# A change to a kernel

A Trainium2 kernel in Tile for eight cores. Each change is traced through the code before it is run; then its result is given, and at the end why.

## The inputs

From the reference program:

~~~python
kernel_name = 'mk_seq_preln_d1_jaxref_r8_8239ca'
~~~

The reference program's inputs, by name, type and shape, before any split over the cores:

~~~text
L0_attn_x: bfloat16 [4, 1024, 128]
L0_attn_wq: bfloat16 [1, 128, 128]
L0_attn_wk: bfloat16 [1, 128, 128]
L0_attn_wv: bfloat16 [1, 128, 128]
L0_attn_wo: bfloat16 [1, 128, 128]
L0_ffn_gate_weight: bfloat16 [8, 128]
L0_ffn_W1: bfloat16 [8, 128, 512]
L0_ffn_b1: bfloat16 [8, 512]
L0_ffn_W2: bfloat16 [8, 512, 128]
L0_ffn_b2: bfloat16 [8, 128]
L0_ffn_Ws1: bfloat16 [128, 512]
L0_ffn_bs1: bfloat16 [512]
L0_ffn_Ws2: bfloat16 [512, 128]
L0_ffn_bs2: bfloat16 [128]
~~~

## The kernel

This version passes the check below.

~~~python
import numpy as np
import ml_dtypes
import concourse.bass as bass
import concourse.tile as tile
from concourse import bass_isa, mybir
from concourse.libnrt import PhysicalAddress, logical_to_physical_core_id
from concourse.replica_groups import get_dma_mask_from_physical
BF = mybir.dt.bfloat16
F32 = mybir.dt.float32
F16 = mybir.dt.float16
ALU = mybir.AluOpType
ACTF = mybir.ActivationFunctionType
AX = mybir.AxisListType
ET = mybir.EngineType
RADD = bass_isa.ReduceOp.add
T, D, F, E = 1024, 128, 512, 8
NT = 4
TOPK = 8192.0
NEG = -1.0e30
GRID = (-0.4, 0.1, 0.4, 0.6, 0.75, 0.9, 1.05, 1.3, 1.8, 2.6)
OFFS = (-0.25, -0.045, -0.012, 0.012, 0.045, 0.25)
TILES = ((0, 3), (1, 2))
def input_shard_spec():
    return {"L0_attn_x": (("core_a", "core_b"), None, None)}
def _consts():
    half = D // 2
    pos = np.arange(T, dtype=np.float32)[:, None]
    fr = np.power(np.float32(10000.0), -np.arange(half, dtype=np.float32) / half)[None, :]
    rad = (pos * fr).astype(np.float32)
    order = np.arange(T).reshape(4, 128, 2).transpose(0, 2, 1).reshape(-1)
    c = np.cos(rad).T[:, order]
    s = np.sin(rad).T[:, order]
    trig = np.concatenate([c, c, s, s], 0).reshape(2, 128, T).transpose(1, 0, 2)
    per_h = []
    p = np.arange(128)
    for h in range(2):
        m = [np.where(2 * p[None, :] + b <= 2 * p[:, None] + h, 0.0, NEG) for b in range(2)]
        per_h.append(np.concatenate([m[0], m[1], m[0].T, m[1].T], 1))
    fold = np.eye(128)
    fold[127, :] = -1.0
    fold[127, 127] = 0.0
    bf = ml_dtypes.bfloat16
    return np.concatenate([np.eye(128), fold], 1).astype(bf), np.ascontiguousarray(trig).astype(bf), np.stack(per_h).astype(bf)
def kernel(tc: tile.TileContext, ins: dict, outs: list) -> None:
    nc = tc.nc
    out = outs[0]
    x = ins["L0_attn_x"]
    eye_np, trig_np, perh_np = _consts()
    eye_d = nc.inline_tensor(eye_np, name="c_eye")
    trig_d = nc.inline_tensor(trig_np, name="c_trig")
    perh_d = nc.inline_tensor(perh_np, name="c_perh")
    from contextlib import ExitStack
    with ExitStack() as st:
        P = st.enter_context(tc.sbuf_pool(name="sb", bufs=1))
        PA = st.enter_context(tc.psum_pool(name="psA", bufs=2))
        PB = st.enter_context(tc.psum_pool(name="psB", bufs=4))
        st.enter_context(tc.manual_schedule(engines={ET.PE, ET.Activation, ET.DVE, ET.Pool, ET.SP}))
        def sb(shape, dt, name):
            return P.tile(shape, dt, name=name)
        def psA(dt=F32):
            return PA.tile([128, 1024 if dt == F32 else 2048], dt, name="pa", tag="pa")
        def psB(dt=F32):
            return PB.tile([128, 512 if dt == F32 else 1024], dt, name="pb", tag="pb")
        nc.scalar.preload_act_table_set("natural_log_exp_and_others")
        xk = sb([128, 8, D], BF, "xk")
        xv = x[0, :, :].rearrange("(j p b) d -> p j (b d)", p=128, b=2)
        nc.sync.dma_start(out=xk[:, 0:4, :].rearrange("p (j b) d -> p j (b d)", b=2), in_=xv[:, 0:2, :])
        nc.scalar.dma_start(out=xk[:, 4:8, :].rearrange("p (j b) d -> p j (b d)", b=2), in_=xv[:, 2:4, :])
        cst = sb([128, 256], BF, "cst")
        nc.gpsimd.dma_start(out=cst[:], in_=eye_d[:, :])
        eye = cst[:, 0:128]
        foldm = cst[:, 128:256]
        w4 = sb([128, 4, D], BF, "w4")
        nc.sync.dma_start(out=w4[:, 1, :], in_=ins["L0_attn_wk"][0, :, :])
        nc.scalar.dma_start(out=w4[:, 0, :], in_=ins["L0_attn_wq"][0, :, :])
        nc.gpsimd.dma_start(out=w4[:, 2, :], in_=ins["L0_attn_wv"][0, :, :])
        nc.gpsimd.dma_start(out=w4[:, 3, :], in_=ins["L0_attn_wo"][0, :, :])
        trig = sb([128, 2, T], BF, "trig")
        nc.sync.dma_start(out=trig[:], in_=trig_d[:, :, :])
        h_sp = nc.sync.partition_id() % 2
        perh = sb([128, 512], BF, "perh")
        nc.sync.dma_start(out=perh[:], in_=perh_d[bass.ds(h_sp, 1), :, :].rearrange("o p f -> p (o f)"))
        gw8 = sb([8, D], BF, "gw8")
        nc.gpsimd.dma_start(out=gw8[:], in_=ins["L0_ffn_gate_weight"][:, :])
        b2s = sb([8, D], BF, "b2s")
        nc.gpsimd.dma_start(out=b2s[:], in_=ins["L0_ffn_b2"][:, :])
        bs2s = sb([1, D], BF, "bs2s")
        nc.gpsimd.dma_start(out=bs2s[:], in_=ins["L0_ffn_bs2"][:].unsqueeze(0))
        W1 = sb([128, 9, F], BF, "W1")
        W1f = sb([128, 9, F], BF, "W1f")
        W2 = sb([128, 9, 4, D], BF, "W2")
        nc.gpsimd.dma_start(out=W1f[127:128, 0:8, :], in_=ins["L0_ffn_b1"][:, :].unsqueeze(0))
        nc.gpsimd.dma_start(out=W1f[127:128, 8, :], in_=ins["L0_ffn_bs1"][:].unsqueeze(0))
        nc.sync.dma_start(out=W1[:, 8, :], in_=ins["L0_ffn_Ws1"][:, :])
        for a in range(0, 8, 4):
            nc.sync.dma_start(out=W1[:, a:a + 4, :], in_=ins["L0_ffn_W1"][a:a + 4, :, :].rearrange("e d f -> d e f"))
        nc.sync.dma_start(out=W2[:, 8, :, :], in_=ins["L0_ffn_Ws2"][:, :].rearrange("(c p) d -> p c d", p=128))
        for a in range(0, 8, 4):
            nc.sync.dma_start(out=W2[:, a:a + 4, :, :].rearrange("p e c d -> p (e c) d"),
                              in_=ins["L0_ffn_W2"][a:a + 4, :, :].rearrange("e (c p) d -> p (e c) d", p=128))
        zz = sb([128, 512], BF, "zz")
        nc.vector.memset(zz[:], 0.0)
        epst = sb([128, 1], F32, "epst")
        nc.vector.memset(epst[:], 1e-5)
        h_dv = nc.vector.partition_id() % 2
        ones = sb([128, 128], BF, "ones")
        nc.vector.memset(ones[:], 1.0)
        arw = sb([128, 8], F32, "arw")
        nc.gpsimd.memset(arw[:], 1.0)
        V = sb([128, 8, 132], BF, "V")
        nc.vector.memset(V[:, :, 128:129], 1.0)
        xnF = sb([128, 2, 256], BF, "xnF")
        nc.gpsimd.memset(xnF[:], 1.0)
        frac = sb([128, 9], F32, "frac")
        for i in range(9):
            nc.gpsimd.memset(frac[:, i:i + 1], i / 8.0)
        NO, NG = len(OFFS), len(GRID)
        idx = sb([128, NO + 1], F32, "idx")
        for i in range(NO + 1):
            nc.gpsimd.memset(idx[:, i:i + 1], float(i))
        Lt = sb([128, NO + 2], F32, "Lt")
        Wt = sb([128, NO + 1], F32, "Wt")
        nc.gpsimd.memset(Lt[:, 0:1], -0.125)
        nc.gpsimd.memset(Lt[:, NO + 1:NO + 2], 0.375)
        gridc = sb([128, NG], F32, "gridc")
        gridw = sb([128, NG - 1], F32, "gridw")
        offs = sb([128, NO], F32, "offs")
        for i in range(NG):
            nc.gpsimd.memset(gridc[:, i:i + 1], GRID[i])
        for i in range(NG - 1):
            nc.gpsimd.memset(gridw[:, i:i + 1], GRID[i + 1] - GRID[i])
        for i in range(NO):
            nc.gpsimd.memset(offs[:, i:i + 1], GRID[0] + OFFS[i])
        ident16 = sb([128, 128], F16, "ident16")
        nc.gpsimd.tensor_copy(ident16[:], eye[:])
        nc.gpsimd.partition_all_reduce(arw[:], arw[:], 128, RADD)
        recv = sb([128, 4, NT, 2, D], BF, "recv")
        nc.gpsimd.memset(recv[:], 0.0)
        S = sb([128, 256], F16, "S")
        h_pe = nc.tensor.partition_id() % 2
        def warm(n):
            pw = psB()
            for i in range(n):
                nc.tensor.matmul(pw[:], zz[:, 0:128], zz[:], start=True, stop=True)
        warm(8)
        wqr = sb([128, 2, D], BF, "wqr")
        wvT = sb([128, 128], BF, "wvT")
        wvo = sb([128, 128], BF, "wvo")
        st1 = sb([128, 8, 6], F32, "st1")
        mv1 = sb([128, 8, 2], F32, "mv1")
        ln1 = sb([128, 8], F32, "ln1")
        rs1 = sb([128, 8], F32, "rs1")
        nb1 = sb([128, 4], F32, "nb1")
        xn = sb([128, 8, D], BF, "xn")
        xnT = sb([128, T], BF, "xnT")
        kT = sb([128, T], BF, "kT")
        qT = sb([128, NT, 128], BF, "qT")
        kr = sb([128, 1024], BF, "kr")
        tA = sb([128, 1024], BF, "tA")
        tB = sb([128, 1024], BF, "tB")
        tAq = sb([128, 512], BF, "tAq")
        tBq = sb([128, 512], BF, "tBq")
        xkv = xk[:].rearrange("p (j b) d -> p j b d", b=2)
        def bns(t):
            nc.vector.bn_stats(st1[:, t, :], xk[:, t, :])
        def bna(t):
            nc.vector.bn_aggr(mv1[:, t, :], st1[:, t, :])
        def rstd(c):
            sl = slice(4 * c, 4 * c + 4)
            nc.scalar.activation(ln1[:, sl], mv1[:, sl, 1], ACTF.Ln, bias=epst[:])
            nc.scalar.activation(rs1[:, sl], ln1[:, sl], ACTF.Exp, scale=-0.5)
        def norm_dve(t):
            nc.vector.tensor_scalar(xn[:, t, :], xk[:, t, :], mv1[:, t, 0:1], rs1[:, t:t + 1], ALU.subtract, ALU.mult)
        def norm_act(t):
            nc.scalar.activation(xn[:, t, :], xk[:, t, :], ACTF.Identity, bias=nb1[:, t:t + 1], scale=rs1[:, t:t + 1])
        v3 = lambda ap: ap.rearrange("p (j q) -> p j q", q=128)
        def own(ap, hreg):
            v = ap.rearrange("p (j hh q) -> p hh j q", hh=2, q=128)[:, bass.ds(hreg, 1), :, :]
            return v.rearrange("p o j q -> p (o j) q")
        def trn(c):
            ptx = psB(BF)
            for t in (4 * c, 4 * c + 2, 4 * c + 1, 4 * c + 3):
                nc.tensor.transpose(ptx[:, (t % 4) * 128:(t % 4 + 1) * 128], xn[:, t, :], eye[:])
            nc.scalar.copy(xnT[:, c * 512:c * 512 + 512], ptx[:, 0:512])
        pks, pqs, pvs = {}, {}, {}
        def wrot(i):
            nc.scalar.activation(wqr[:, i, 0:64], w4[:, i, 64:128], ACTF.Copy, scale=-1.0)
            nc.scalar.copy(wqr[:, i, 64:128], w4[:, i, 0:64])
        kq = sb([128, 1024], BF, "kq")
        qq = sb([128, 512], BF, "qq")
        def kmm(c):
            cs = slice(c * 512, c * 512 + 512)
            pk = pks[c] = psA()
            nc.tensor.matmul(pk[:, 512:1024], wqr[:, 1, :], xnT[:, cs], start=True, stop=True)
            nc.tensor.matmul(pk[:, 0:512], w4[:, 1, :], xnT[:, cs], start=True, stop=True)
            if c == 0:
                nc.scalar.copy(kr[:, cs], pk[:, 512:1024])
            else:
                nc.scalar.copy(kq[:], pk[:])
        def qmm(c):
            cs = slice(c * 512, c * 512 + 512)
            pq = pqs[c] = psB()
            nc.tensor.matmul(v3(pq[:, 0:256]), w4[:, 0, :], own(xnT[:, cs], h_pe), start=True, stop=True)
            nc.tensor.matmul(v3(pq[:, 256:512]), wqr[:, 0, :], own(xnT[:, cs], h_pe), start=True, stop=True)
            if c == 1:
                nc.scalar.copy(qq[:], pq[:])
        def vmm(c):
            pvv = psB()
            for b in range(4):
                nc.tensor.matmul(pvv[:, b * 128:(b + 1) * 128], xnT[:, (4 * c + b) * 128:(4 * c + b + 1) * 128], wvo[:], start=True, stop=True)
            nc.scalar.copy(V[:, 4 * c:4 * c + 4, 0:128], pvv[:].rearrange("p (b m) -> p b m", m=128))
        def krope(c):
            cs = slice(c * 512, c * 512 + 512)
            k0, k1 = (pks[0][:, 0:512], kr[:, cs]) if c == 0 else (kq[:, 0:512], kq[:, 512:1024])
            nc.vector.tensor_tensor(tA[:, cs], k0, trig[:, 0, cs], ALU.mult)
            nc.vector.tensor_tensor(tB[:, cs], k1, trig[:, 1, cs], ALU.mult)
            nc.vector.tensor_tensor(kT[:, cs], tA[:, cs], tB[:, cs], ALU.add)
        def qrope(c):
            cs = slice(c * 512, c * 512 + 512)
            qs = slice(c * 256, c * 256 + 256)
            pq = pqs[0] if c == 0 else qq
            nc.vector.tensor_tensor(v3(tAq[:, qs]), v3(pq[:, 0:256]), own(trig[:, 0, cs], h_dv), ALU.mult)
            nc.vector.tensor_tensor(v3(tBq[:, qs]), v3(pq[:, 256:512]), own(trig[:, 1, cs], h_dv), ALU.mult)
            nc.vector.tensor_tensor(qT[:, 2 * c:2 * c + 2, :].rearrange("p j q -> p (j q)"), tAq[:, qs], tBq[:, qs], ALU.add)
        def wfold(e, on_act=True):
            pfo = psB()
            nc.tensor.matmul(pfo[:], foldm[:], W1[:, e, :], start=True, stop=True)
            if on_act:
                nc.scalar.copy(W1f[0:127, e, :], pfo[0:127, :])
            else:
                nc.vector.tensor_copy(W1f[0:127, e, :], pfo[0:127, :])
        gwT = sb([128, 8], BF, "gwT")
        nmax = sb([128, NT], F32, "nmax")
        dg = sb([128, NT, 128], BF, "dg")
        x2 = sb([128, NT, D], F32, "x2")
        rc = sb([128, NT], F32, "rc")
        st2 = sb([128, NT, 6], F32, "st2")
        mv2 = sb([128, NT, 2], F32, "mv2")
        ve2 = sb([128, NT], F32, "ve2")
        rs2 = sb([128, NT], F32, "rs2")
        xn2 = sb([128, NT, D], BF, "xn2")
        PT = sb([128, NT, 1024], BF, "PT")
        xn2T = sb([128, 2, 256], BF, "xn2T")
        mx = sb([128, NT], F32, "mx")
        th = sb([128, NT, 8], F32, "th")
        num = sb([128, NT, 8], F32, "num")
        ex = sb([128, NT, 8], F32, "ex")
        sm = sb([128, NT], F32, "sm")
        sc = sb([128, NT, 8], F32, "sc")
        s16 = sb([128, NT, 8], F16, "s16")
        sps, tps, pvt = {}, {}, {}
        pos = {j: 2 * hf + i for hf in range(2) for i, j in enumerate(TILES[hf])}
        def smm(j):
            n = 256 * (j + 1)
            s_ps = sps[j] = psA() if j >= 2 else psB()
            for k0 in range(0, n, 512):
                k1 = min(n, k0 + 512)
                nc.tensor.matmul(s_ps[:, k0:k1], qT[:, j, :], kT[:, k0:k1], start=True, stop=k1 != n)
            nc.tensor.matmul(s_ps[:, n - 256:n], eye[:], perh[:, 0:256], start=False, stop=True)
        def smax(j):
            n = 256 * (j + 1)
            nc.vector.tensor_reduce(nmax[:, j:j + 1], sps[j][:, 0:n], AX.X, ALU.max, negate=True)
            nc.vector.tensor_scalar(dg[:, j, :], eye[:], nmax[:, j:j + 1], None, ALU.mult)
        def tmm(j):
            nb = 2 * (j + 1)
            t_ps = tps[j] = psA() if j >= 2 else psB()
            for kb in range(nb):
                o = t_ps[:, kb * 128:(kb + 1) * 128]
                nc.tensor.matmul(o, kT[:, kb * 128:(kb + 1) * 128], qT[:, j, :], start=True, stop=False)
                if kb >= nb - 2:
                    i = kb - (nb - 2)
                    nc.tensor.matmul(o, eye[:], perh[:, 256 + i * 128:256 + (i + 1) * 128], start=False, stop=False)
                nc.tensor.matmul(o, ones[:], dg[:, j, :], start=False, stop=True)
        def pexp(j):
            n = 256 * (j + 1)
            nc.scalar.activation(PT[:, j, 0:n], tps[j][:, 0:n], ACTF.Exp, scale=1.0 / 128.0)
        def pvmm(j):
            nb = 2 * (j + 1)
            hf, i = divmod(pos[j], 2)
            if hf not in pvt:
                pvt[hf] = psB()
            pv = pvt[hf]
            for kb in range(nb):
                nc.tensor.matmul(pv[:, i * 256:i * 256 + 129], PT[:, j, kb * 128:(kb + 1) * 128], V[:, kb, 0:129], start=(kb == 0), stop=(kb == nb - 1))
        def resid_a(j):
            hf, i = divmod(pos[j], 2)
            pv = pvt[hf]
            s = pos[j]
            nc.vector.reciprocal(rc[:, s:s + 1], pv[:, i * 256 + 128:i * 256 + 129])
            nc.vector.scalar_tensor_tensor(x2[:, s, :], pv[:, i * 256:i * 256 + 128], rc[:, s:s + 1], xkv[:, j, bass.ds(h_dv, 1), :].rearrange("p o d -> p (o d)"), ALU.mult, ALU.add)
        def resid_b(j):
            s = pos[j]
            nc.vector.bn_stats(st2[:, s, :], x2[:, s, :])
            nc.vector.bn_aggr(mv2[:, s, :], st2[:, s, :])
        def rstd2(hf):
            js = slice(2 * hf, 2 * hf + 2)
            nc.scalar.activation(ve2[:, js], mv2[:, js, 1], ACTF.Ln, bias=epst[:])
            nc.scalar.activation(rs2[:, js], ve2[:, js], ACTF.Exp, scale=-0.5)
        def norm2(hf):
            for s in (2 * hf, 2 * hf + 1):
                nc.vector.tensor_scalar(xn2[:, s, :], x2[:, s, :], mv2[:, s, 0:1], rs2[:, s:s + 1], ALU.subtract, ALU.mult)
        ptns, lgs = {}, {}
        def trn2(hf):
            ptn = ptns[hf] = psB(BF)
            for i in range(2):
                nc.tensor.transpose(ptn[:, i * 128:(i + 1) * 128], xn2[:, 2 * hf + i, :], eye[:])
            if hf == 0:
                nc.scalar.copy(xn2T[:, hf, :], ptn[:, 0:256])
                nc.scalar.copy(xnF[0:127, hf, :], ptn[0:127, 0:256])
            else:
                nc.vector.tensor_copy(xn2T[:, hf, :], ptn[:, 0:256])
        def logit(hf):
            lg = lgs[hf] = psB()
            for i in range(2):
                nc.tensor.matmul(lg[:, i * 8:i * 8 + 8], xn2T[:, hf, i * 128:(i + 1) * 128], gwT[:], start=True, stop=True)
        def lmax(hf):
            nc.vector.tensor_reduce(mx[:, 2 * hf:2 * hf + 2], lgs[hf][:, 0:16].rearrange("p (i e) -> p i e", e=8), AX.X, ALU.max, negate=True)
        def ltanh(hf):
            for i in range(2):
                s = 2 * hf + i
                nc.scalar.activation(th[:, s, :], lgs[hf][:, i * 8:i * 8 + 8], ACTF.Tanh, bias=mx[:, s:s + 1])
        def score(hf):
            ss = slice(2 * hf, 2 * hf + 2)
            f = lambda t: t[:, ss, :].rearrange("p j e -> p (j e)")
            nc.vector.tensor_scalar(f(num), f(th), -1.0, 1.0, ALU.mult, ALU.add)
            nc.vector.reciprocal(f(num), f(num))
            for s in (2 * hf, 2 * hf + 1):
                nc.vector.scalar_tensor_tensor(ex[:, s, :], th[:, s, :], 1.0, num[:, s, :], ALU.add, ALU.mult, accum_out=sm[:, s:s + 1])
            nc.vector.reciprocal(sm[:, ss], sm[:, ss])
            for s in (2 * hf, 2 * hf + 1):
                nc.vector.tensor_scalar(s16[:, s, :], ex[:, s, :], sm[:, s:s + 1], -0.125, ALU.mult, ALU.add)
        def score_f32(hf):
            for s in (2 * hf, 2 * hf + 1):
                nc.vector.tensor_scalar(sc[:, s, :], ex[:, s, :], sm[:, s:s + 1], None, ALU.mult)
        mad = sb([128, 1], F32, "mad")
        madt = sb([128, 1], F32, "madt")
        mads = sb([128, 16], F16, "mads")
        gt = sb([128, NG], F32, "gt")
        def mad_a():
            nc.vector.tensor_scalar(mads[:], s16[:, 0:2, :].rearrange("p j e -> p (j e)"), 1e-6, None, ALU.max, ALU.add, accum_out=mad[:])
            nc.gpsimd.partition_all_reduce(madt[:], mad[:], 128, RADD)
        def mad_b():
            nc.vector.tensor_scalar(madt[:], madt[:], 2.0 / 2048.0, None, ALU.mult)
            nc.vector.tensor_scalar(gt[:], gridc[:], madt[:], None, ALU.mult)
        bns(0)
        bns(1)
        bna(0)
        bns(2)
        bna(1)
        bns(3)
        bna(2)
        bna(3)
        rstd(0)
        wrot(1)
        bns(4)
        bns(5)
        nc.vector.scalar_tensor_tensor(nb1[:], mv1[:, 0:4, 0], -1.0, rs1[:, 0:4], ALU.mult, ALU.mult)
        norm_dve(0)
        norm_act(1)
        norm_dve(2)
        norm_act(3)
        bna(4)
        bns(6)
        bna(5)
        bns(7)
        bna(6)
        bna(7)
        pt = psB(BF)
        nc.tensor.transpose(pt[:, 0:128], w4[:, 2, :], eye[:])
        nc.scalar.copy(wvT[:], pt[:, 0:128])
        trn(0)
        warm(2)
        rstd(1)
        wrot(0)
        kmm(0)
        for t in range(4, 8):
            norm_dve(t)
        krope(0)
        pvo = psB()
        nc.tensor.matmul(pvo[:, 0:128], wvT[:], w4[:, 3, :], start=True, stop=True)
        nc.scalar.copy(wvo[:], pvo[:, 0:128])
        wfold(8)
        trn(1)
        qmm(0)
        qrope(0)
        vmm(0)
        kmm(1)
        qmm(1)
        vmm(1)
        smm(0)
        smm(1)
        wfold(0)
        wfold(1)
        hts = [sb([128, 4, 256], BF, f"h{i}") for i in range(18)]
        order = [(e, hf) for hf in range(2) for e in [8] + list(range(8))]
        rest = []
        def mm1(u, split=False):
            e, hf = order[u]
            pm = psA()
            for c in range(4):
                nc.tensor.matmul(pm[:, c * 256:(c + 1) * 256], W1f[:, e, c * 128:(c + 1) * 128], xnF[:, hf, :], start=True, stop=True)
            hv = hts[u][:].rearrange("p c t -> p (c t)")
            if split:
                nc.scalar.activation(hv[:, 0:512], pm[:, 0:512], ACTF.Gelu_apprx_tanh)
                rest.append((hv[:, 512:1024], pm[:, 512:1024]))
            else:
                nc.scalar.activation(hv, pm[:], ACTF.Gelu_apprx_tanh)
        def gelu_rest():
            for o, i in rest:
                nc.scalar.activation(o, i, ACTF.Gelu_apprx_tanh)
        krope(1)
        qrope(1)
        smax(0)
        smm(3)
        smm(2)
        wfold(2)
        smax(1)
        tmm(0)
        pexp(0)
        tmm(1)
        pexp(1)
        wfold(3)
        smax(3)
        pvmm(0)
        pvmm(1)
        tmm(3)
        pexp(3)
        wfold(4)
        smax(2)
        wfold(5)
        resid_a(0)
        resid_b(0)
        resid_a(1)
        tmm(2)
        pexp(2)
        resid_b(1)
        pgw = psB(BF)
        nc.tensor.transpose(pgw[:, 0:8], gw8[:], eye[0:8, 0:8])
        nc.scalar.activation(gwT[:], pgw[:, 0:8], ACTF.Copy, scale=0.5)
        pvmm(3)
        wfold(6)
        pvmm(2)
        resid_a(3)
        resid_b(3)
        resid_a(2)
        rstd2(0)
        wfold(7)
        resid_b(2)
        norm2(0)
        rstd2(1)
        nc.scalar.preload_act_table_set("gelu_apprx_tanh_and_others")
        trn2(0)
        logit(0)
        norm2(1)
        lmax(0)
        ltanh(0)
        mm1(0, split=True)
        trn2(1)
        logit(1)
        lmax(1)
        ltanh(1)
        score(0)
        mad_a()
        gelu_rest()
        nc.scalar.copy(xnF[0:127, 1, :], ptns[1][0:127, 0:256])
        mm1(1)
        score(1)
        mad_b()
        ys = {}
        def mm2(u):
            e, hf = order[u]
            if e == 8 or e % 2 == 0:
                ys[u] = psB()
            else:
                ys[u] = ys[u - 1]
            o = 256 if e % 2 == 1 else 0
            for i in range(2):
                for c in range(4):
                    nc.tensor.matmul(ys[u][:, o + i * 128:o + (i + 1) * 128], hts[u][:, c, i * 128:(i + 1) * 128], W2[:, e, c, :], start=(c == 0), stop=(c == 3))
        def step(u):
            mm2(u)
            if u + 2 < 18:
                mm1(u + 2)
        pst = psB(F16)
        sf16 = s16[:].rearrange("p j e -> p (j e)")
        for i in range(2):
            nc.tensor.transpose(pst[0:16, i * 128:(i + 1) * 128], sf16[:, i * 16:(i + 1) * 16], ident16[:])
        sS = sb([16, 256], F16, "sS")
        nc.vector.tensor_copy(sS[:], pst[0:16, 0:256])
        scf = sc[:].rearrange("p j e -> p (j e)")
        with tc.collective(replica_groups=[list(range(8))], shared_outs=[S[:], recv[:]], sems=4) as cc:
            ssem, osemA, osemB, osemC = cc.sems
            osem = {0: osemA, 1: osemA, 2: osemB, 3: osemC}
            inc = cc.remote_dma_broadcast_einops(S[:], sS[:], remote_sem=ssem, repeat="R p c -> S (R p) c")
            acc = sb([128, NT, D], F32, "acc")
            ysb = sb([128, NT, D, 8], BF, "ysb")
            yg = sb([128, NT, D, 8], BF, "yg")
            g = sb([128, NT, 8], BF, "g")
            def shared(u):
                hf = order[u][1]
                nc.vector.tensor_tensor(acc[:, 2 * hf:2 * hf + 2, :], x2[:, 2 * hf:2 * hf + 2, :], ys[u][:, 0:256].rearrange("p (j d) -> p j d", d=D), ALU.add)
            def yin(u, n):
                return ys[u][:, 0:256 * n].rearrange("p (e j d) -> p e j d", j=2, d=D)
            def yout(t, u, n):
                e, hf = order[u]
                return t[:, 2 * hf:2 * hf + 2, :, e:e + n].rearrange("p j d e -> p e j d")
            def evac_dve(u):
                for n in range(2):
                    e, hf = order[u + n]
                    nc.vector.tensor_copy(ysb[:, 2 * hf:2 * hf + 2, :, e], ys[u][:, 256 * n:256 * n + 256].rearrange("p (j d) -> p j d", d=D))
            def evac_act(u):
                for n in range(2):
                    e, hf = order[u + n]
                    nc.scalar.copy(ysb[:, 2 * hf:2 * hf + 2, :, e], ys[u][:, 256 * n:256 * n + 256].rearrange("p (j d) -> p j d", d=D))
            def egate(u):
                e, hf = order[u]
                o = 256 if e % 2 == 1 else 0
                nc.vector.tensor_tensor(yg[:, 2 * hf:2 * hf + 2, :, e], ys[u][:, o:o + 256].rearrange("p (j d) -> p j d", d=D),
                                        g[:, 2 * hf:2 * hf + 2, e:e + 1].to_broadcast([128, 2, D]), ALU.mult)
            def late(s, e0, e1):
                nc.vector.tensor_tensor(yg[:, s, :, e0:e1], ysb[:, s, :, e0:e1], g[:, s, e0:e1].unsqueeze(1).to_broadcast([128, D, e1 - e0]), ALU.mult)
            gT = sb([8, NT * 128], BF, "gT")
            pfs = {}
            def total_mm(s, es):
                pfs[s] = psB()
                o = pfs[s][:, 0:128]
                nc.tensor.matmul(o, gT[:, s * 128:(s + 1) * 128], b2s[:], start=True, stop=False)
                nc.tensor.matmul(o, ones[0:1, 0:128], bs2s[:], start=False, stop=False)
                for e in es:
                    nc.tensor.matmul(o, eye[:], yg[:, s, :, e], start=False, stop=(e == es[-1]))
            def total(s):
                j = TILES[s // 2][s % 2]
                nc.vector.tensor_tensor(recv[:, 0, j, 0, :], pfs[s][:, 0:128], acc[:, s, :], ALU.add)
            def partial(s):
                nc.vector.tensor_tensor(acc[:, s, :], pfs[s][:, 0:128], acc[:, s, :], ALU.add)
            def finish(s):
                j = TILES[s // 2][s % 2]
                nc.vector.scalar_tensor_tensor(recv[:, 0, j, 0, :], ys[17][:, 256 + (s % 2) * 128:256 + (s % 2) * 128 + 128], gl[:, s:s + 1], acc[:, s, :], ALU.mult, ALU.add)
            def send(ss):
                for arm in tc.SwitchCoreId([ET.Pool], n=128):
                    rank = arm.logical % 8
                    tgt = logical_to_physical_core_id(arm.logical - rank, 0, trn_type="TRN2")
                    if rank != 0:
                        mask = get_dma_mask_from_physical(arm.pa.phys, tgt)
                        pa = PhysicalAddress.from_phys(tgt)
                        for s in ss:
                            j = TILES[s // 2][s % 2]
                            cc.remote_dma(recv[:, rank // 2, j, rank % 2, :], recv[:, 0, j, 0, :], remote_sem=osem[s], pid=pa.pnc, routing_id=pa.rid, dma_engine_mask=mask)
                    else:
                        n = 0
                        for r in range(1, 8):
                            src = logical_to_physical_core_id(arm.logical + r, 0, trn_type="TRN2")
                            n += bin(get_dma_mask_from_physical(src, tgt)).count("1")
                        for q in dict.fromkeys(osem[s].name if False else id(osem[s]) for s in ss):
                            mine = [s for s in ss if id(osem[s]) == q]
                            cc.wait_inc(osem[mine[0]], len(mine) * n, acquire=[recv[:, b, TILES[s // 2][s % 2], :, :] for s in mine for b in range(4)])
            def store(s, eng):
                j = TILES[s // 2][s % 2]
                eng.dma_start(out=out[:, j * 256:(j + 1) * 256, :].rearrange("b (p hh) d -> p b (hh d)", hh=2), in_=recv[:, :, j, :, :].rearrange("p b h d -> p b (h d)"))
            scr = [sb([128, 256], F16, f"scr{i}") for i in range(10)]
            def count(src, m, thr_ap, n, tag):
                cnt = sb([128, n], F32, f"cnt{tag}")
                tot = sb([128, n], F32, f"tot{tag}")
                for i in range(n):
                    nc.vector.tensor_scalar(scr[i][:, 0:m], src, thr_ap[:, i:i + 1], None, ALU.is_ge, ALU.add, accum_out=cnt[:, i:i + 1])
                nc.gpsimd.partition_all_reduce(tot[:], cnt[:], 128, RADD)
                return tot
            def crossing(tot, n, target, tag):
                den = sb([128, n], F32, f"den{tag}")
                fr = sb([128, n], F32, f"fr{tag}")
                nc.vector.scalar_tensor_tensor(den[:], tot[:, 0:n], 1e-3, tot[:, 1:n + 1], ALU.add, ALU.subtract)
                nc.vector.reciprocal(den[:], den[:])
                nc.vector.scalar_tensor_tensor(fr[:], tot[:, 0:n], -target, den[:], ALU.add, ALU.mult)
                nc.vector.tensor_scalar(fr[:], fr[:], 0.0, 1.0, ALU.max, ALU.min)
                return fr
            step(0)
            tot = count(sf16, 32, gt, NG, "l")
            shared(0)
            step(1)
            step(2)
            fr = crossing(tot, NG - 1, TOPK / 8, "l")
            est = sb([128, 1], F32, "est")
            nc.vector.scalar_tensor_tensor(fr[:], fr[:], 1.0, gridw[:], ALU.mult, ALU.mult, accum_out=est[:])
            nc.vector.tensor_scalar(Lt[:, 1:NO + 1], offs[:], est[:], madt[:], ALU.add, ALU.mult)
            nc.vector.tensor_tensor(Wt[:], Lt[:, 1:NO + 2], Lt[:, 0:NO + 1], ALU.subtract)
            score_f32(0)
            score_f32(1)
            evac_dve(1)
            step(3)
            cc.wait_inc(ssem, inc, acquire=[S[:]])
            tot = count(S[:], 256, Lt[:, 1:NO + 1], NO, "a")
            step(4)
            evac_act(3)
            step(5)
            nge = sb([128, 1], F32, "nge")
            ga = sb([128, NO + 1], F32, "ga")
            oa = sb([128, NO + 1], F32, "oa")
            lo = sb([128, 1], F32, "lo")
            w = sb([128, 1], F32, "w")
            nc.vector.tensor_scalar(ga[:, 0:NO], tot[:], TOPK, None, ALU.is_ge, ALU.add, accum_out=nge[:])
            nc.vector.scalar_tensor_tensor(oa[:], idx[:], nge[:], Wt[:], ALU.is_equal, ALU.mult, accum_out=w[:])
            nc.vector.scalar_tensor_tensor(ga[:], idx[:], nge[:], Lt[:, 0:NO + 1], ALU.is_equal, ALU.mult, accum_out=lo[:])
            t9 = sb([128, 9], F32, "t9")
            nc.vector.scalar_tensor_tensor(t9[:], frac[:], w[:], lo[:].to_broadcast([128, 9]), ALU.mult, ALU.add)
            tot = count(S[:], 256, t9, 9, "b")
            step(6)
            evac_act(5)
            step(7)
            step(8)
            evac_act(7)
            step(9)
            shared(9)
            step(10)
            step(11)
            evac_act(10)
            w8 = sb([128, 1], F32, "w8")
            fsum = sb([128, 1], F32, "fsum")
            tau = sb([128, 1], F32, "tau")
            nc.vector.tensor_scalar(w8[:], w[:], 0.125, None, ALU.mult)
            fr = crossing(tot, 8, TOPK, "b")
            nc.vector.tensor_reduce(fsum[:], fr[:], AX.X, ALU.add)
            nc.vector.scalar_tensor_tensor(tau[:], fsum[:], w8[:], lo[:], ALU.mult, ALU.add)
            nc.vector.scalar_tensor_tensor(g[:].rearrange("p j e -> p (j e)"), sf16, tau[:], scf, ALU.is_ge, ALU.mult)
            gl = sb([128, NT], F32, "gl")
            nc.vector.tensor_copy(gl[:], g[:, :, 7])
            late(0, 0, 8)
            late(1, 0, 8)
            step(12)
            step(13)
            egate(12)
            egate(13)
            pgt = psB(BF)
            for j in range(NT):
                nc.tensor.transpose(pgt[0:8, j * 128:(j + 1) * 128], g[:, j, :], eye[:])
            nc.vector.tensor_copy(gT[:], pgt[0:8, 0:512])
            late(2, 0, 2)
            late(3, 0, 2)
            step(14)
            egate(14)
            total_mm(0, list(range(8)))
            total_mm(1, list(range(8)))
            total(0)
            total(1)
            send([0, 1])
            store(0, nc.sync)
            store(1, nc.sync)
            step(15)
            egate(15)
            step(16)
            egate(16)
            mm2(17)
            total_mm(2, list(range(7)))
            total_mm(3, list(range(7)))
            partial(2)
            finish(2)
            partial(3)
            finish(3)
            send([2, 3])
            store(2, nc.sync)
            store(3, nc.scalar)
~~~

## The check

Each version is built for the chip and then run in the instruction-level simulator with its race detector on. The run must end, and the outputs must be finite and agree with the reference within bounds. A version can fail by a data race, a semaphore race, a deadlock, NaN or inf, wrong values, a read of memory that it has not written, or a refusal by the build. The simulator fills memory that was never written with NaN and refuses most reads of bytes that still belong to an earlier tile. Tile gives a tile its slot at its first write; tiles of one tag take their slots in the order in which the code first writes them, while other ready work may be reordered; a deadlock over slots is found when the kernel is built.

## Change 1, to the kernel above

~~~diff
--- before.py
+++ after.py
@@ -126,11 +126,11 @@
         gridw = sb([128, NG - 1], F32, "gridw")
         offs = sb([128, NO], F32, "offs")
         for i in range(NG):
-            nc.gpsimd.memset(gridc[:, i:i + 1], GRID[i])
+            nc.gpsimd.memset(gridc[:, i:i + 1], (GRID[i]) * 2.0 / 4096.0)
         for i in range(NG - 1):
-            nc.gpsimd.memset(gridw[:, i:i + 1], GRID[i + 1] - GRID[i])
+            nc.gpsimd.memset(gridw[:, i:i + 1], (GRID[i + 1] - GRID[i]) * 2.0 / 4096.0)
         for i in range(NO):
-            nc.gpsimd.memset(offs[:, i:i + 1], GRID[0] + OFFS[i])
+            nc.gpsimd.memset(offs[:, i:i + 1], (GRID[0] + OFFS[i]) * 2.0 / 4096.0)
         ident16 = sb([128, 128], F16, "ident16")
         nc.gpsimd.tensor_copy(ident16[:], eye[:])
         nc.gpsimd.partition_all_reduce(arw[:], arw[:], 128, RADD)
@@ -257,9 +257,12 @@
                 k1 = min(n, k0 + 512)
                 nc.tensor.matmul(s_ps[:, k0:k1], qT[:, j, :], kT[:, k0:k1], start=True, stop=k1 != n)
             nc.tensor.matmul(s_ps[:, n - 256:n], eye[:], perh[:, 0:256], start=False, stop=True)
-        def smax(j):
+        def smax(j, d=True):
             n = 256 * (j + 1)
             nc.vector.tensor_reduce(nmax[:, j:j + 1], sps[j][:, 0:n], AX.X, ALU.max, negate=True)
+            if d:
+                diag(j)
+        def diag(j):
             nc.vector.tensor_scalar(dg[:, j, :], eye[:], nmax[:, j:j + 1], None, ALU.mult)
         def tmm(j):
             nb = 2 * (j + 1)
@@ -304,44 +307,23 @@
             ptn = ptns[hf] = psB(BF)
             for i in range(2):
                 nc.tensor.transpose(ptn[:, i * 128:(i + 1) * 128], xn2[:, 2 * hf + i, :], eye[:])
-            if hf == 0:
-                nc.scalar.copy(xn2T[:, hf, :], ptn[:, 0:256])
-                nc.scalar.copy(xnF[0:127, hf, :], ptn[0:127, 0:256])
-            else:
-                nc.vector.tensor_copy(xn2T[:, hf, :], ptn[:, 0:256])
+        lg = None
         def logit(hf):
-            lg = lgs[hf] = psB()
-            for i in range(2):
-                nc.tensor.matmul(lg[:, i * 8:i * 8 + 8], xn2T[:, hf, i * 128:(i + 1) * 128], gwT[:], start=True, stop=True)
-        def lmax(hf):
-            nc.vector.tensor_reduce(mx[:, 2 * hf:2 * hf + 2], lgs[hf][:, 0:16].rearrange("p (i e) -> p i e", e=8), AX.X, ALU.max, negate=True)
-        def ltanh(hf):
+            nonlocal lg
+            if lg is None:
+                lg = psB()
             for i in range(2):
                 s = 2 * hf + i
-                nc.scalar.activation(th[:, s, :], lgs[hf][:, i * 8:i * 8 + 8], ACTF.Tanh, bias=mx[:, s:s + 1])
-        def score(hf):
-            ss = slice(2 * hf, 2 * hf + 2)
-            f = lambda t: t[:, ss, :].rearrange("p j e -> p (j e)")
-            nc.vector.tensor_scalar(f(num), f(th), -1.0, 1.0, ALU.mult, ALU.add)
-            nc.vector.reciprocal(f(num), f(num))
-            for s in (2 * hf, 2 * hf + 1):
-                nc.vector.scalar_tensor_tensor(ex[:, s, :], th[:, s, :], 1.0, num[:, s, :], ALU.add, ALU.mult, accum_out=sm[:, s:s + 1])
-            nc.vector.reciprocal(sm[:, ss], sm[:, ss])
-            for s in (2 * hf, 2 * hf + 1):
-                nc.vector.tensor_scalar(s16[:, s, :], ex[:, s, :], sm[:, s:s + 1], -0.125, ALU.mult, ALU.add)
+                nc.tensor.matmul(lg[:, s * 8:s * 8 + 8], xn2T[:, hf, i * 128:(i + 1) * 128], gwT[:], start=True, stop=True)
         def score_f32(hf):
             for s in (2 * hf, 2 * hf + 1):
                 nc.vector.tensor_scalar(sc[:, s, :], ex[:, s, :], sm[:, s:s + 1], None, ALU.mult)
         mad = sb([128, 1], F32, "mad")
         madt = sb([128, 1], F32, "madt")
-        mads = sb([128, 16], F16, "mads")
+        mads = sb([128, 32], F16, "mads")
         gt = sb([128, NG], F32, "gt")
-        def mad_a():
-            nc.vector.tensor_scalar(mads[:], s16[:, 0:2, :].rearrange("p j e -> p (j e)"), 1e-6, None, ALU.max, ALU.add, accum_out=mad[:])
-            nc.gpsimd.partition_all_reduce(madt[:], mad[:], 128, RADD)
-        def mad_b():
-            nc.vector.tensor_scalar(madt[:], madt[:], 2.0 / 2048.0, None, ALU.mult)
-            nc.vector.tensor_scalar(gt[:], gridc[:], madt[:], None, ALU.mult)
+        z = sb([128, NT, 8], F32, "z")
+        fl = lambda t: t[:].rearrange("p j e -> p (j e)")
         bns(0)
         bns(1)
         bna(0)
@@ -410,62 +392,72 @@
                 nc.scalar.activation(o, i, ACTF.Gelu_apprx_tanh)
         krope(1)
         qrope(1)
-        smax(0)
+        smax(0, False)
         smm(3)
         smm(2)
-        wfold(2)
-        smax(1)
+        smax(1, False)
+        diag(0)
+        diag(1)
         tmm(0)
         pexp(0)
         tmm(1)
         pexp(1)
+        smax(3)
+        wfold(2)
         wfold(3)
-        smax(3)
         pvmm(0)
         pvmm(1)
+        smax(2, False)
+        resid_a(0)
+        diag(2)
         tmm(3)
         pexp(3)
-        wfold(4)
-        smax(2)
-        wfold(5)
-        resid_a(0)
+        tmm(2)
+        pexp(2)
         resid_b(0)
         resid_a(1)
-        tmm(2)
-        pexp(2)
         resid_b(1)
         pgw = psB(BF)
         nc.tensor.transpose(pgw[:, 0:8], gw8[:], eye[0:8, 0:8])
         nc.scalar.activation(gwT[:], pgw[:, 0:8], ACTF.Copy, scale=0.5)
+        wfold(4, False)
         pvmm(3)
+        wfold(5)
+        pvmm(2)
         wfold(6)
-        pvmm(2)
+        wfold(7)
         resid_a(3)
         resid_b(3)
         resid_a(2)
         rstd2(0)
-        wfold(7)
         resid_b(2)
         norm2(0)
         rstd2(1)
         nc.scalar.preload_act_table_set("gelu_apprx_tanh_and_others")
+        warm(3)
         trn2(0)
+        norm2(1)
+        nc.vector.tensor_copy(xn2T[:, 0, :], ptns[0][:, 0:256])
+        warm(1)
+        trn2(1)
         logit(0)
-        norm2(1)
-        lmax(0)
-        ltanh(0)
+        nc.vector.tensor_copy(xnF[0:127, 0, :], xn2T[0:127, 0, :])
+        nc.vector.tensor_copy(xn2T[:, 1, :], ptns[1][:, 0:256])
         mm1(0, split=True)
-        trn2(1)
         logit(1)
-        lmax(1)
-        ltanh(1)
-        score(0)
-        mad_a()
+        nc.vector.tensor_reduce(mx[:], lg[:, 0:32].rearrange("p (i e) -> p i e", e=8), AX.X, ALU.max)
+        nc.vector.tensor_tensor(z[:], lg[:, 0:32].rearrange("p (i e) -> p i e", e=8), mx[:].unsqueeze(2).to_broadcast([128, NT, 8]), ALU.subtract)
+        nc.scalar.activation(fl(th), fl(z), ACTF.Tanh)
+        nc.vector.tensor_copy(xnF[0:127, 1, :], xn2T[0:127, 1, :])
         gelu_rest()
-        nc.scalar.copy(xnF[0:127, 1, :], ptns[1][0:127, 0:256])
         mm1(1)
-        score(1)
-        mad_b()
+        nc.vector.tensor_scalar(fl(num), fl(th), -1.0, 1.0, ALU.mult, ALU.add)
+        nc.vector.reciprocal(fl(num), fl(num))
+        nc.vector.scalar_tensor_tensor(fl(ex), fl(th), 1.0, fl(num), ALU.add, ALU.mult)
+        nc.vector.tensor_reduce(sm[:], ex[:], AX.X, ALU.add)
+        nc.vector.reciprocal(sm[:], sm[:])
+        for s in range(NT):
+            nc.vector.tensor_scalar(s16[:, s, :], ex[:, s, :], sm[:, s:s + 1], -0.125, ALU.mult, ALU.add)
         ys = {}
         def mm2(u):
             e, hf = order[u]
@@ -478,13 +470,16 @@
                 for c in range(4):
                     nc.tensor.matmul(ys[u][:, o + i * 128:o + (i + 1) * 128], hts[u][:, c, i * 128:(i + 1) * 128], W2[:, e, c, :], start=(c == 0), stop=(c == 3))
         def step(u):
-            mm2(u)
             if u + 2 < 18:
                 mm1(u + 2)
+            mm2(u)
+        step(0)
+        mm1(3)
         pst = psB(F16)
         sf16 = s16[:].rearrange("p j e -> p (j e)")
         for i in range(2):
             nc.tensor.transpose(pst[0:16, i * 128:(i + 1) * 128], sf16[:, i * 16:(i + 1) * 16], ident16[:])
+        mm2(1)
         sS = sb([16, 256], F16, "sS")
         nc.vector.tensor_copy(sS[:], pst[0:16, 0:256])
         scf = sc[:].rearrange("p j e -> p (j e)")
@@ -573,10 +568,12 @@
                 nc.vector.scalar_tensor_tensor(fr[:], tot[:, 0:n], -target, den[:], ALU.add, ALU.mult)
                 nc.vector.tensor_scalar(fr[:], fr[:], 0.0, 1.0, ALU.max, ALU.min)
                 return fr
-            step(0)
+            nc.vector.tensor_scalar(mads[:], sf16, 1e-6, None, ALU.max, ALU.add, accum_out=mad[:])
+            nc.gpsimd.partition_all_reduce(madt[:], mad[:], 128, RADD)
+            nc.vector.tensor_scalar(gt[:], gridc[:], madt[:], None, ALU.mult)
             tot = count(sf16, 32, gt, NG, "l")
             shared(0)
-            step(1)
+            evac_dve(1)
             step(2)
             fr = crossing(tot, NG - 1, TOPK / 8, "l")
             est = sb([128, 1], F32, "est")
@@ -585,7 +582,6 @@
             nc.vector.tensor_tensor(Wt[:], Lt[:, 1:NO + 2], Lt[:, 0:NO + 1], ALU.subtract)
             score_f32(0)
             score_f32(1)
-            evac_dve(1)
             step(3)
             cc.wait_inc(ssem, inc, acquire=[S[:]])
             tot = count(S[:], 256, Lt[:, 1:NO + 1], NO, "a")
~~~

### Trace

1. Hunks in order.
 - `gridc`, `gridw`, `offs` memsets gain a factor 2/4096 (SBUF, Pool).
 - `smax` is split into `smax` and `diag` (`nmax`, `dg`).
 - `trn2` loses its copies. `logit` writes one shared `lg` (tag pb). `lmax`, `ltanh`, `score`, `mad_a`, `mad_b` go. `mads` becomes 32 wide, and `z`, `fl` appear.
 - The main order around `tmm`, `wfold`, `pvmm`, `trn2`, `logit` and the scores is rewritten (pa, pb).
 - `step` runs `mm1(u + 2)` before `mm2(u)`. `step(0)`, `mm1(3)`, `mm2(1)` move ahead of the collective.
 - Inside the collective, `step(0)` is replaced by the mean code, `step(1)` by `evac_dve(1)`, and the later `evac_dve(1)` is removed.

2. Scale. Previously `madt` was the sum over 128*16 = 2048 scores times 2/2048, from half 0 only. Now it is the raw sum over 128*32 = 4096, and the factor 2/4096 sits in the constants. `gt = gridc*madt` carries it once. `est` sums `fr*gridw` and is added to `offs`, both scaled, before `* madt`: once again. The end limits -0.125 and 0.375 of `Lt` are absolute and unchanged. Only the sample behind the mean differs, so the bracket search keeps its meaning.

3. Is every `dg[j]` written before `tmm(j)`? `diag(0)`, `diag(1)` precede `tmm(0)`; `smax(3)` keeps d=True; `smax(2, False)` is followed by `diag(2)` before `tmm(2)`. Each `nmax` column precedes its `diag`. All four are covered.

4. pa slots (2). `smm(3)` and `smm(2)` hold both. `tmm(3)` needs `smax(3)` done, `tmm(2)` needs `smax(2)` and `diag(2)`. On VectorE `diag(2)` stands behind `resid_a(0)`, which needs `pvmm(0)`; on TensorE that is ahead of `tmm(3)`. No cycle.

5. pb slots (4). `TILES` gives pos 0→0, 3→1, 1→2, 2→3, so `pvt[0]` holds j=0,3 and `pvt[1]` holds j=1,2; both stay until `resid_a(3)` and `resid_a(2)`. The other two rotate: wfold2, wfold3 (ACT copies), pgw (ACT), wfold4 (VectorE copy after `resid_b(1)`), wfold5, 6, 7 (ACT, ahead of `rstd2(0)`). `resid_b(1)` needs only `pvmm(1)`, long issued, so wfold4 is released. The ACT copies of 5 to 7 wait on TensorE work that needs `pexp(3)`, `pexp(2)`, which are earlier on ACT. This drains.

6. Does `pvmm(3)` with start=True in the bank of j=0 harm j=0? The Trainium skill's PSUM page says such a matmul clears bits over the bank, not data. Group 0 is complete, and `resid_a(0)` precedes `pvmm(3)` in code on the same tile, so the dependency orders the read before the write.

7. Gate path. `nonlocal lg` binds to the `lg = None` of `kernel`, so the Python is valid. Half 0 writes columns 0:16, half 1 columns 16:32, each by closed one-matmul groups; bit clearing between them costs nothing. `xn2T[:, 0, :]` is copied from `ptns[0]` before `logit(0)`; `xn2T[:, 1, :]` before `logit(1)`. `xnF[0:127, 0, :]` is copied from `xn2T` before `mm1(0)`; half 1 before `mm1(10)`. Row 127 keeps its memset 1.0.

8. `z = lg - mx`: one PSUM and one SBUF input, legal on VectorE. `mx` no longer has negate, and the subtraction replaces the bias, so the value equals the old one. `ex` = (1+t)/(1-t), `sm` is a float32 sum over the last axis, shape [128, 4]. `s16` is filled for s=0..3. The numbers match.

9. TensorE order then: `mm1(0)`, logit1, `mm1(1)`, `mm1(2)`, `mm2(0)`, `mm1(3)`, pst transposes, `mm2(1)`. `mm1(2)` needs pa from gelu 0, whose second half follows the Tanh on ACT. That Tanh needs `z`, which needs `logit(1)`, already ahead on TensorE. `mm1(3)` needs gelu 1. pst needs `s16`, which needs only the Tanh. pb at that time: `lg` until `z`, ys0, pst, ys1: it fits. No deadlock.

10. `step` bookkeeping. `step(0)` gives `mm1(2)`, `mm2(0)`; then `mm1(3)` and `mm2(1)` replace `step(1)`; `step(2)` gives `mm1(4)`, `mm2(2)`; `step(15)` gives `mm1(17)`. Every unit is produced once.

11. Does `evac_dve(1)` find its data at its new place? `order[0]=(8,0)`, `order[1]=(0,0)`, `order[2]=(1,0)`. In `mm2(1)`, e=0 is even: `ys[1] = psB()`, o=0, writing columns 0:256. In `mm2(2)`, e=1: `ys[2] = ys[1]`, o=256, writing columns 256:512. `evac_dve(1)` loops `for n in range(2)` and reads `ys[u][:, 256 * n:256 * n + 256]` with u=1: columns 0:256 for n=0, columns 256:512 for n=1.

12. The code now reads `shared(0)`, `evac_dve(1)`, `step(2)`. The only `mm2(2)` is inside that `step(2)`, after the evacuation. Tile takes dependencies from code order, so the n=1 copy depends on no write of those columns, and `mm2(2)` is made to follow it as a later write. Could another writer of this tile fill columns 256:512? The tile's only accessors are `mm2(1)`, `mm2(2)` and this evacuation; none has written that half yet. The bank was used by earlier pb tiles (folds, transposes, warm-up), so the bytes belong to an earlier tile.

13. Could the other evacuations share this? `evac_act(3)` follows `step(4)`, `evac_act(5)` follows `step(6)`, `evac_act(7)` follows `step(8)`, `evac_act(10)` follows `step(11)`: each pair is complete. Only `evac_dve(1)` is early. If the read were let through, `ysb` for e=1, half 0 would be wrong and `late(0, 0, 8)` would carry it to the output.

14. Remaining: the mean's `partition_all_reduce` on Pool now follows the broadcast. It needs `mad` from `sf16`, already written, and `gt` follows it before `count`. No wait is lost. `mads` and `z` add under 200 bytes per partition.

15. Weighing: slots, scale and gate math close. The read of `ys[1][:, 256:512]` before `mm2(2)` happens on every schedule, since code order fixes the dependency. It should be met first as a read of bytes that this tile has not written, ahead of any comparison of values.

Verdict before the run: it reads memory that it has not written, or goes out of bounds (chance of passing: 3 in 100).

### Result

The version read memory that it had not written, or went out of bounds.

~~~text
concourse.bass_interp.WorkerFailure: Worker process crashed during simulation: 1 (exit code 1), 2 (exit code 1), 4 (exit code 1), 8 (exit code 1)
Worker 1 raised RuntimeError: Attempt to read data for psum tensor pb_599 (id: 44) accessed memory that's potentially conflicting with
- pb_527 (line 63, id: 33)
(The other workers' errors are in this exception's `raised`, and on stderr.)
~~~

## Trying a fix

Steps 11 and 12 found this fault: `pb_599` is likely `ys[1]`, whose columns 256:512 `evac_dve(1)` reads before `mm2(2)`; `pb_527` is the earlier pb tile still owning bytes there. The repair must put `step(2)` ahead of that read, still before `crossing`.

~~~diff
--- before.py
+++ after.py
@@ -574,6 +574,6 @@
             tot = count(sf16, 32, gt, NG, "l")
             shared(0)
+            step(2)
             evac_dve(1)
-            step(2)
             fr = crossing(tot, NG - 1, TOPK / 8, "l")
             est = sb([128, 1], F32, "est")
~~~

With `step(2)` first, both halves of `ys[1]` are written before they are copied. VectorE now waits there for `mm2(2)`, which needs the activation of unit 2 and nothing later on VectorE; `mm1(4)` ahead of it needs only a pa slot that ScalarE frees. `ys[3]` can take the slot of `lg`, so pb should not jam. What remains is a second fault hidden by the crash, such as values moved by the mean over all scores. Chance of passing: 88 in 100.

The patched version passed the check.

The run confirms that the read of the unwritten half was the fault and that no second one stood behind it in this check; the patched version was not run on a chip. The patch cures the order and gives up only the place of the evacuation ahead of `step(2)`, which could never work. The copy could also stand after `score_f32(1)`, as in the kernel that passed; the fault asks only that `step(2)` precede the copy, not that it precede `crossing`. No run tested the other hunks alone.

## Why change 1 failed

Tile draws dependencies from code order, so a read waits only for writes that stand before it in the code. A tile filled by two calls may be read whole only after both. In the kernel above, `step(1)` and `step(2)` both preceded the evacuation, and that order alone protected it.

A chip would be harmed: the copy would take leftover bank contents into `ysb` for expert 1 of half 0, and `late(0, 0, 8)` and `late(1, 0, 8)` would gate them into the result with no error (not run).

The trace in hindsight. The true cause was reached: steps 11 and 12 decided it. Step 4 holds. Step 5 holds too, though it leaves out that `tmm(0)` and `tmm(1)` take pb tiles before wfold2 and wfold3. Step 7 is true where it says "half 1 before `mm1(10)`", but it checks one unit too late: `order[9]` is (8, 1), so the first unit that reads half 1 of `xnF` is `mm1(9)`; the copy stands before that as well. The patched version keeps those lines and passes, so no slot deadlock or gate error that the check can see stood behind the fault.

To carry over. When a read of a tile filled by several calls is moved, or one of those calls is, list which call writes each column range and check that the writer of every range that is read stands earlier in the code, not only the call that allocates the tile.
